# A change to a kernel

A Trainium2 kernel in raw Bass. Each change is traced through the code before it is run; then its result is given, and at the end why.

## The inputs

From the reference program:

~~~python
kernel_name = 'mk_adaln_ffn_d1_seqx_r2_fff9f0'
~~~

The reference program's inputs, by name, type and shape:

~~~text
x: float32 [4, 1024, 512]
cond_256: float32 [4, 128]
L0_cond_q_right: float32 [4, 128]
L0_cond_spectral_gate: float32 [1, 1, 1, 128]
L0_ffn_gate_w: float32 [8, 512]
L0_ffn_fc1_w: float32 [8, 2048, 512]
L0_ffn_fc1_b: float32 [8, 1, 2048]
L0_ffn_fc2_w: float32 [8, 2048, 512]
L0_ffn_fc2_b: float32 [8, 1, 512]
~~~

## The kernel

This version passes the check below. Parts that the changes do not touch are left out, as marked.

~~~python
from contextlib import ExitStack
import concourse.bass as bass
from concourse import mybir
F32 = mybir.dt.float32
F32R = mybir.dt.float32r
I32 = mybir.dt.int32
BF16 = mybir.dt.bfloat16
ACT = mybir.ActivationFunctionType
ALU = mybir.AluOpType
X = mybir.AxisListType.X
ds = bass.ds
P = 128
def program(nc, x, cond, q_right, spectral, gate_w, fc1_w, fc1_b, fc2_w, fc2_b, out):
    B, S, D = x.shape
    E, H, _ = fc1_w.shape
    TOKENS = B * S
    TOPK = 2
    CAP = TOPK * (TOKENS // E)
    Q = D // P
    TJ = TOKENS // P
    HT = H // P
    SLAB = 512
    SB = SLAB // P
    BLOCKS = E * CAP // P
    GROUPS = HT // 2
    STEPS = 2 * HT
    UNIT = SLAB // 2
# ... lines 28 to 37 left out
    NOWHERE = 1 << 20
    RECORD = 16
    A22, A11, A12, S1, S2, S3, S4 = range(7)
# ... lines 41 to 47 stand in the diff
    PHASE2 = (13, 14, 15, 12) + tuple(range(12))
    VERSIONS = STEPS - KEPT
    x_rows = x.rearrange("b s d -> (b s) d")
# ... lines 51 to 59 left out
    with ctx:
        def sb(name, shape, dt=F32, where=ctx):
            return where.enter_context(nc.sbuf_tensor(name, shape, dt))
        def sem(name):
            return ctx.enter_context(nc.semaphore(name))
        ident = sb("ident", [P, P])
        rot = sb("rot", [P, Q, Q])
        b1T = sb("b1T", [P, E * HT])
# ... lines 68 to 75 left out
        w1c_hi = sb("w1c_hi", [P, 2, 7, 2 * P], F32R)
        w1c_lo = sb("w1c_lo", [P, 2, 7, 2 * P], F32R)
# ... lines 78 to 96 left out
        before = sb("before", [P, P], where=early)
# ... lines 98 to 138 left out
        yc_hi = sb("yc_hi", [P, 7, 2, SLAB], F32R)
        yc_lo = sb("yc_lo", [P, 7, 2, SLAB], F32R)
        w2_hi = sb("w2_hi", [P, 3, D], F32R)
        w2_lo = sb("w2_lo", [P, 3, D], F32R)
        h1 = sb("h1", [P, HT, SLAB])
        yfull = sb("yfull", [P, Q, 2 * SLAB])
        h_hi = sb("h_hi", [P, 3, SLAB], F32R)
        h_lo = sb("h_lo", [P, 3, SLAB], F32R)
        s2 = sb("s2", [P, SLAB])
        s3 = sb("s3", [P, SLAB])
        x_blk = sb("x_blk", [P, 4, D])
        x_turned = sb("x_turned", [P, SB, Q, P])
        rows = sb("rows", [P, SB, D])
# ... lines 152 to 159 stand in the diff
        hp = ps[:, 4:6, :]
        wp_all = ps[:, 6, :]
        xp_all = ps[:, 7, :]
        xth = ps[:, :, :].rearrange("p a (b n) -> p (a b) n", b=2)
        logits_hl = xp_all.rearrange("p (j a e) -> p j a e", a=2, e=E)
        ahead_ps = hp[:, 0, 0:TOPK * E]
        token_ps = [bank[:, 256:256 + 2 * NB].rearrange("p (a n) -> p a n", a=2) for bank in (hp[:, 1, :], wp_all)]
# ... lines 167 to 177 left out
        small_T, b1_T, b1_kept = sem("small_T"), sem("b1_T"), sem("b1_kept")
# ... lines 179 to 188 left out
        hots_ready, hots_used, slots_ready = sem("hots_ready"), sem("hots_used"), sem("slots_ready")
        tables_ready, signs_ready = sem("tables_ready"), sem("signs_ready")
        dve_chain = sem("dve_chain")
        w1_T, w1_sums, w1_hi_ready, w1_ready = sem("w1_T"), sem("w1_sums"), sem("w1_hi_ready"), sem("w1_ready")
        w2_hi_ready, w2_ready = sem("w2_hi_ready"), sem("w2_ready")
        w1a_hi_ready, w1a_ready = sem("w1a_hi_ready"), sem("w1a_ready")
        blk_in = [sem(f"blk_in{c}") for c in range(2)]
# ... lines 196 to 202 stand in the diff
        p5_done, p6_done, p7_done = sem("p5_done"), sem("p6_done"), sem("p7_done")
        c11_seeded, s2_ready, s3_ready = sem("c11_seeded"), sem("s2_ready"), sem("s3_ready")
        c12_done, c21_kept, c22_done = sem("c12_done"), sem("c21_kept"), sem("c22_done")
        h_hi_ready, h_ready = sem("h_hi_ready"), sem("h_ready")
        bits_set, eo_seeded = sem("bits_set"), sem("eo_seeded")
        fc2_step, eo_done = sem("fc2_step"), sem("eo_done")
        rows_in, b2_in, rows_out = sem("rows_in"), sem("b2_in"), sem("rows_out")
        sums_ready = sem("sums_ready")
        def rotated_by(e, t, n):
            return 6 * t + n if e == 0 else 6 * e + 6 + 3 * t + n
        def y_ready(e, slot):
            return 7 * e + (NEXT_ORDER if e else FIRST_ORDER).index(slot) + 1
        def version(N):
            e, n = N // STEPS, N % STEPS
            return e * VERSIONS + (n if n < HT else n - KEPT)
        def last_step(v):
            e, n = v // VERSIONS, v % VERSIONS
            return e * STEPS + (n if n < HT - KEPT else n + KEPT)
        def load_cut(eng, to, rows_128, arrived):
            cut = rows_128.rearrange("(hq r) (k dq c) -> dq r k hq c", r=BLK, k=Q, c=BLK)
# ... lines 223 to 228 stand in the diff
            else:
                eng.wait_ge(fc2_step, (HT - 1) * (N // HT) + N % HT + 1)
        block = ctx.enter_context(nc.Block())
        @block.sync
        def _(sp):
# ... lines 234 to 255 left out
            def cut_x(V):
                sp.wait_ge(cut_out[V % 2], 16 * (V // 2 + 1))
                for bb in range(2):
                    load_cut(sp, x_blk[:, V % 2 * 2 + bb, :], slots_dram[V % 2, bb], cut_in[V % 2])
# ... lines 260 to 272 left out
            for e in range(E):
                last = e == E - 1
                for g in range(GROUPS):
                    G, N = e * GROUPS + g, e * STEPS + 2 * g
                    if e and not last and g == 2:
                        cut_x(4 * e + 3)
                    if e and e < E - 2 and g == 5:
                        cut_x(4 * e + 4)
                    if e and e < E - 2 and g == 6:
# ... lines 282 to 293 stand in the diff
                    N = e * STEPS + HT + tile
                    if tile >= KEPT and version(N) + 3 < E * VERSIONS:
                        load_w2(version(N) + 3)
                    if e == 0 and tile == 6:
                        cut_x(4)
                    if e == 0 and tile == 11:
                        cut_x(5)
# ... lines 301 to 303 left out
        def _(pool):
            chain = [0]
            def link(ins):
                chain[0] += 1
                ins.then_inc(pool_chain, 1)
# ... lines 309 to 314 left out
            for a in range(2):
                for i, j in NEGATIVE[a]:
                    ins = pool.memset(sign[:, a, i, j:j + 1], -1.0)
# ... lines 318 to 370 left out
            def finish_records():
# ... lines 372 to 388 left out
                for k in range(TOPK):
                    ins = pool.tensor_tensor(record_parts[:, k, :, 1], gate_parts[:, 3 + k, :], gate_parts[:, 5, :], ALU.mult)
                ins.then_inc(records_ready, 1)
                pool.wait_ge(records_ready, 1)
            def scatter_records(columns):
                for c in columns:
                    pool.indirect_dma_start(
                        table_dram, bass.IndirectOffsetOnAxis(ap=slot_row[:, c:c + 1], axis=0),
                        records[:, 2 * c:2 * c + RECORD], None, bounds_check=E * CAP - 1, oob_is_err=False).then_inc(records_out, 16)
# ... lines 398 to 403 left out
            def scatter_rows(s):
                for b in range(SB):
                    at = SB * s + b
                    pool.wait_ge(sums_ready, at + 1)
# ... lines 408 to 417 left out
            pool.wait_ge(slots_ready, 2)
            gather_x(0)
            finish_records()
            store_x(0)
            load_b2(0)
# ... lines 423 to 442 stand in the diff
                last = e == E - 1
                if e and not last:
                    bring_x(4 * e + 3)
# ... lines 446 to 453 left out
                pool.wait_ge(h_ready, e * STEPS + HT + SB)
# ... lines 455 to 461 left out
        def _(act):
            act.wait_ge(squares_ready, 1)
            act.activation(nrm[:, 2:4], nrm[:, 0:2], ACT.Sqrt).then_inc(norms_ready, 1)
            def w1_high_parts(G, part):
# ... lines 466 to 468 left out
                else:
                    act.wait_ge(w1_sums, 4 * (G + 1))
                    act.activation(w1c_hi[:, G, 3:7, :], w1t[:, 4:8, :], ACT.Copy).then_inc(w1_hi_ready, 1)
            def keep_logits(g):
# ... lines 473 to 475 left out
                act.activation(logitsT[:, g % 2, :], hp[0:2 * E, g % 2, :], ACT.Copy).then_inc(logitsT_kept, 1)
            for u in range(UNITS):
# ... lines 478 to 480 left out
                act.activation(xT_hi[:, u % XBUF, :], eo[:, u % Q, :], ACT.Copy).then_inc(xT_hi_ready, 1)
                if u % Q == Q - 1 and u >= Q:
                    keep_logits(u // Q - 1)
            keep_logits(CHUNKS - 1)
            w1_high_parts(0, 0)
# ... lines 486 to 492 stand in the diff
            act.activation(ex[:, :, :], dl[:, :, :], ACT.Exp).then_inc(exps_ready, 1)
            act.wait_ge(part_ready, 1)
            for k, (hot_t, hot_q) in enumerate(((hot_t0, hot_q0), (hot_t1, hot_q1))):
                act.wait_ge(hot_t_ready, k + 1)
                act.activation(hot_q[:, :, 1, :, :], hot_t[:, :, :, :], ACT.Copy, scale=part_f[:, :]).then_inc(hots_p_ready, 1)
            act.wait_ge(shifted, 2)
            act.activation(gate_parts[:, 1, :], gate_parts[:, 0, :], ACT.Exp).then_inc(exps_ready, 1)
            def w1_high(G):
                act.wait_ge(w1_sums, 4 * (G + 1))
                if G >= 2:
                    act.wait_ge(p3_done, G - 1)
                act.activation(w1c_hi[:, G % 2, :, :], w1t[:, 1:8, :], ACT.Copy).then_inc(w1_hi_ready, 1)
# ... lines 505 to 510 left out
            def y_high(e, slot, made, src):
                act.wait_ge(rotated, rotated_by(e, 1, 3 if e else 6))
                if made:
                    act.wait_ge(yt_done, 4 * e + made)
                if e:
                    act.wait_ge(p3_done, GROUPS * e)
                act.activation(yc_hi[:, slot, :, :], src, ACT.Copy).then_inc(yc_hi_ready, 1)
            y11, y12 = yfull[:, 0:2, 0:SLAB], yfull[:, 0:2, SLAB:2 * SLAB]
            y21, y22 = yfull[:, 2:4, 0:SLAB], yfull[:, 2:4, SLAB:2 * SLAB]
            def first_term(src, to, parts=range(Q)):
                for i in parts:
                    act.activation(to(i), src, ACT.Copy, scale=rot[:, i, 0:1]).then_inc(y0_done, 1)
            def first_of_slab(e, t, parts):
                act.wait_ge(cut_T, 8 * (e - 1) + 4 * (t + 1))
                act.wait_ge(yc_ready, 7 * e)
                first_term(x_turned[:, :, 0, :],
                           lambda i: yfull[:, i, t * SLAB:(t + 1) * SLAB].rearrange("p (b n) -> p b n", b=SB), parts)
            def running(G):
                return ps[:, 3 * (G % 2), :]
# ... lines 530 to 570 stand in the diff
            act.wait_ge(records_ready, 1)
            for e in range(E):
                last = e == E - 1
                for g in range(GROUPS):
                    G, N = e * GROUPS + g, e * STEPS + 2 * g
                    odd_bias = b1T[:, e * HT + 2 * g + 1:e * HT + 2 * g + 2]
                    if e and g == 0:
                        seed_c11(G)
                    act.wait_ge(p6_done, G + 1)
                    if G:
                        act.wait_ge(c12_done, G)
                    act.activation(s2[:, :], running(G), ACT.Copy).then_inc(s2_ready, 1)
                    if G == 0:
                        y_high(0, T4, 4, y21)
# ... lines 585 to 596 stand in the diff
                        act.wait_ge(h_ready, N - (HT if g == 0 else 0))
                    act.activation(s3[:, :], running(G), ACT.Copy).then_inc(s3_ready, 1)
                    if G == 0:
                        keep_c11(N)
# ... lines 601 to 619 stand in the diff
                        await_step(act, N - 2)
# ... lines 621 to 626 stand in the diff
                        w1_high(G + 2)
                for tile in range(HT):
                    N = e * STEPS + HT + tile
                    if tile == 0:
                        act.wait_ge(c12_done, GROUPS * (e + 1))
                        seed_eo(2 * e + 1, 2)
                        act.wait_ge(c21_kept, GROUPS * (e + 1))
                        seed_eo(2 * e + 1, 3)
                    await_step(act, N - 3)
                    act.activation(h_hi[:, N % 3, :], h1[:, PHASE2[tile], :], ACT.Relu).then_inc(h_hi_ready, 1)
                    if tile >= KEPT:
                        w2_high(N)
                    if not last:
                        item = tile if e else tile - 1
# ... lines 641 to 659 left out
        def _(dve):
# ... lines 661 to 791 left out
            def make_scores():
                e2, sm, s1, s2_, both = (gate_parts[:, n, :] for n in range(1, 6))
                dve.wait_ge(sums_made, 1)
                dve.wait_ge(exps_ready, 2)
                link(dve.reciprocal(s1, sm))
                link(dve.tensor_tensor(s2_, e2, s1, ALU.mult))
                link(dve.tensor_tensor(both, s1, s2_, ALU.add))
                dve.reciprocal(both, both).then_inc(scores_ready, 1)
# ... lines 800 to 812 left out
            def w1_low(G):
                dve.wait_ge(w1_hi_ready, G + 1)
                dve.tensor_tensor(w1c_lo[:, G % 2, :, :], w1t[:, 1:8, :], w1c_hi[:, G % 2, :, :].bitcast(F32),
                                  ALU.subtract).then_inc(w1_ready, 1)
# ... lines 817 to 821 left out
            y11, y12 = yfull[:, 0:2, 0:SLAB], yfull[:, 0:2, SLAB:2 * SLAB]
            y21, y22 = yfull[:, 2:4, 0:SLAB], yfull[:, 2:4, SLAB:2 * SLAB]
            def y_sum(e, n):
# ... lines 825 to 835 stand in the diff
                    dve.tensor_tensor(y12, y22, y12 if e else ps[:, 4:6, :], ALU.subtract).then_inc(yt_done, 1)
                if n == 3:
                    dve.wait_ge(yt_done, 4 * e + 2)
                    dve.wait_ge(yc_ready, y_ready(e, B21))
                    dve.tensor_tensor(y21, y21, y11, ALU.subtract).then_inc(yt_done, 1)
            def y_low(e, slot, src):
                dve.wait_ge(yc_hi_ready, y_ready(e, slot))
                dve.tensor_tensor(yc_lo[:, slot, :, :], src, yc_hi[:, slot, :, :].bitcast(F32), ALU.subtract
                                  ).then_inc(yc_ready, 1)
            def turn_x(V):
                e, u = V // 4 + 1, V % 4
                if u == 0 and e > 1:
                    dve.wait_ge(rotated, rotated_by(e - 1, 1, 3))
                if u == 1:
                    dve.wait_ge(yc_ready, y_ready(e - 1, T1))
                if u == 2:
                    dve.wait_ge(rotated, rotated_by(e, 0, 3))
                dve.wait_ge(cut_in[V % 2], 2 * W1_DMAS * 16 * (V // 2 + 1))
                for bb in range(2):
# ... lines 855 to 887 stand in the diff
                dve.scalar_tensor_tensor(h_lo[:, N % 3, :], full, 0.0, h_hi[:, N % 3, :].bitcast(F32), ALU.max, ALU.subtract
                                         ).then_inc(h_ready, 1)
            def read_table():
                after = slice(2 * NB, BLOCKS)
                empty = slot_row[:, :].bitcast(F32)
                dve.wait_ge(table_in, 16 * E)
                dve.wait_ge(slots_ready, 2)
                link(dve.tensor_scalar(empty, table[:, :, 0], 0.0, float(SKIP), ALU.is_equal, ALU.mult))
                dve.tensor_scalar(gather_row[:, after], table[:, after, 0], -1.0, 0.0, ALU.add, ALU.max)
                dve.scalar_tensor_tensor(scatter_row[:, :], table[:, :, 0], -1.0, empty, ALU.add, ALU.add
                                         ).then_inc(tables_ready, 1)
            def add_rows(s, blocks):
                dve.wait_ge(rows_in, 16 * SB * (s + 1))
                for b in blocks:
                    at = SB * s + b
                    to = slab_rows[s % 2][:, b, :]
                    dve.wait_ge(eo_done, at + 1)
                    dve.scalar_tensor_tensor(to, ps[:, EO[s % 2] + b, :], table[:, at, 1:2], to, ALU.mult, ALU.add
                                             ).then_inc(sums_ready, 1)
# ... lines 907 to 922 stand in the diff
            y_low(0, T1, t1)
            y_sum(0, 3)
            y_low(0, T3, y12)
            y_low(0, T4, y21)
            y_low(0, B22, y22)
            dve.wait_ge(b1_kept, 1)
            dve.wait_ge(records_ready, 1)
# ... lines 930 to 941 stand in the diff
                dve.wait_ge(c21_kept, N // STEPS * GROUPS + N % STEPS // 2 + 1)
                dve.tensor_tensor(h_lo[:, N % 3, :], s3[:, :], h_hi[:, N % 3, :].bitcast(F32), ALU.subtract
                                  ).then_inc(h_ready, 1)
            def turn_and_sum(G):
                turn_w1(G)
                sum_w1(G, 0)
                sum_w1(G, 1)
# ... lines 949 to 955 stand in the diff
            w2_low(1)
            low_of_c21(1)
            turn_and_sum(2)
            for e in range(E):
                last = e == E - 1
                for g in range(GROUPS):
                    G, N = e * GROUPS + g, e * STEPS + 2 * g
                    if G == 0:
# ... lines 964 to 1006 stand in the diff
                    if tile >= KEPT:
                        w2_low(N)
                    item = tile if e else tile - 1
                    if not last:
                        if tile == (0 if e else HT - 1) and e < E - 2:
                            turn_x(4 * e + 4)
# ... lines 1013 to 1024 left out
                        if item == 9:
                            y_low(e + 1, B21, y21)
                        if item == 10:
                            y_sum(e + 1, 3)
                        if item == 11:
                            y_low(e + 1, T3, y12)
                        if item == 12:
# ... lines 1032 to 1040 stand in the diff
        def _(pe):
            pe.wait_ge(consts_ready, 1)
            pe.wait_ge(small_in, 48)
            pe.wait_ge(gw_in, 16)
            pe.transpose(small_ps, small[0:9, :], ident[0:9, 0:9])
            for q in range(Q):
                ins = pe.transpose(gw_ps[:, q * E:(q + 1) * E], gw_nat[:, q * P:(q + 1) * P], ident[0:E, 0:E])
            ins.then_inc(small_T, 1)
            def take_logits(u):
                bank = hp[0:2 * E, (u // Q) % 2, :]
# ... lines 1051 to 1055 left out
                pe.matmul(bank, grot_hl[:, q, :], xT_lo[:, u % XBUF, :], start=False, stop=(q == Q - 1)).then_inc(xT_used, 1)
            def turn_logits(g):
                pe.wait_ge(logitsT_kept, g + 1)
                for t in range(XC):
                    at = (g * XC + t) * 2 * E
                    ins = pe.transpose(xp_all[:, at:at + 2 * E], logitsT[:, g % 2, t * P:(t + 1) * P],
                                       ident[0:2 * E, 0:2 * E])
                ins.then_inc(logits_T, 1)
            for u in range(UNITS + LAG):
                if u < UNITS:
# ... lines 1066 to 1069 left out
                    for t in range(XC):
                        ins = pe.transpose(eo[:, u % Q, t * P:(t + 1) * P],
# ... lines 1072 to 1086 left out
            def find_tokens(k, parts, before_k):
                hot_b, hot_q = ((hot_b0, hot_q0), (hot_b1, hot_q1))[k]
                pe.wait_ge(hots_p_ready, k + 1)
                for part in range(parts):
                    pe.wait_ge(hots_ready, before_k + part + 1)
                    for j in range(part * TJ // parts, (part + 1) * TJ // parts):
                        ins = pe.matmul(token_ps[k], hot_b[:, j // 2, :, j % 2], hot_q[:, j // 2, :, :, j % 2],
                                        start=(j == 0), stop=(j == TJ - 1))
                ins.then_inc(hots_used, 1)
# ... lines 1096 to 1101 stand in the diff
            find_tokens(1, 2, 4)
            idle(3)
            for b in range(2 * SB):
                if 0 < b < 2 * SB - 2:
                    idle(3)
                pe.wait_ge(x0_in[b], 16)
                if b == 2 * SB - 2:
                    pe.wait_ge(slots_ready, 2)
# ... lines 1110 to 1123 stand in the diff
                    hi, lo = w1c_hi[:, par, o, rows_], w1c_lo[:, par, o, rows_]
                    pe.matmul(bank, hi, yc_hi[:, y, q, :], start=first and q == 0, stop=False, skip_group_check=True)
                    pe.matmul(bank, hi, yc_lo[:, y, q, :], start=False, stop=False, skip_group_check=True)
                    ins = pe.matmul(bank, lo, yc_hi[:, y, q, :], start=False, stop=last and q == 1, skip_group_check=True)
                ins.then_inc(done, 1)
            def fc2(N):
# ... lines 1130 to 1132 left out
                pe.wait_ge(h_hi_ready, N + 1)
                pe.wait_ge(w2_hi_ready, v + 1)
                if tile == HT - 1:
                    pe.wait_ge(h_ready, N + 1)
                    pe.wait_ge(w2_ready, v + 1)
                    for b in range(SB):
# ... lines 1139 to 1141 left out
                        ins = pe.matmul(eo_s[:, b, :], h_lo[:, c, blk], w2_hi[:, w, :], start=False, stop=True, skip_group_check=True)
# ... lines 1143 to 1154 left out
                for b in range(SB):
                    blk = slice(b * P, (b + 1) * P)
                    ins = pe.matmul(eo_s[:, b, :], h_hi[:, c, blk], w2_lo[:, w, :], start=False, stop=False, skip_group_check=True)
                ins.then_inc(fc2_step, 1)
            def fc2_end(N):
                eo_s = ps[:, EO[1]:EO[1] + SB, :]
                for b in range(SB):
                    blk = slice(b * P, (b + 1) * P)
                    for n in range(N, N + 3):
                        c, w = n % 3, version(n) % 3
                        if b == 0:
                            pe.wait_ge(w2_ready, version(n) + 1)
                            pe.wait_ge(h_ready, n + 1)
                        pe.matmul(eo_s[:, b, :], h_hi[:, c, blk], w2_hi[:, w, :], start=False, stop=False, skip_group_check=True)
                        pe.matmul(eo_s[:, b, :], h_hi[:, c, blk], w2_lo[:, w, :], start=False, stop=False, skip_group_check=True)
                        ins = pe.matmul(eo_s[:, b, :], h_lo[:, c, blk], w2_hi[:, w, :], start=False, stop=n == N + 2,
                                        skip_group_check=True)
# ... lines 1172 to 1196 stand in the diff
                    pe.wait_ge(yc_ready, y_ready(G // GROUPS, B21))
                pe.wait_ge(c11_seeded, G + 1)
                product(A12, B21, G % 2, ps[:, BANK_C11, :], False, True, p2_done)
            def p5(G):
# ... lines 1201 to 1242 stand in the diff
                        pe.wait_ge(yc_ready, y_ready(e, T4))
                    pe.wait_ge(s3_ready, G + 1)
                    product(A22, T4, par, bank, False, True, p4_done)
                    if g == 0:
                        pe.wait_ge(yc_ready, y_ready(e, B22))
                    pe.wait_ge(c22_done, G + 1)
# ... lines 1249 to 1274 left out
~~~

## The check

Each version is built for the chip and then run in the instruction-level simulator with its race detector on. The run must end, and the outputs must be finite and agree with the reference within bounds. A version can fail by a data race, a semaphore race, a deadlock, NaN or inf, wrong values, a read of memory that it has not written, or a refusal by the build. The simulator fills memory that was never written with NaN and refuses most reads of bytes that still belong to an earlier tile.

## Change 1, to the kernel above

~~~diff
--- before.py
+++ after.py
@@ -41,7 +41,8 @@
     B11, B21, T2, T3, T1, T4, B22 = range(7)
     FIRST_ORDER = (B11, B21, T2, T1, T3, T4, B22)
     NEXT_ORDER = (B11, T1, T2, B21, T3, T4, B22)
-    BANK_C11, BANK_P5 = 1, 2
+    BANK_C11, BANK_P5, BANK_FIRST = 1, 2, 7
+    BANK_UPPER, BANK_THIRD = (0, 1), 2
     EO = (4, 0)
     ROWS1 = 12
     KEPT = 3
@@ -152,8 +153,10 @@
         b2_bc = sb("b2_bc", [P, D])
         x0_rows = h1[:, 0:2 * SB, :]
         t1 = x_turned[:, 2:4, :, :].rearrange("p b q n -> p (b q n)").rearrange("p (k n) -> p k n", k=2)
-        diag = rows[:, 0:2, :].rearrange("p b (k n) -> p (b k) n", n=P)
-        x_upper = x_turned[:, :, :, :].rearrange("p b q n -> p (b q n)").rearrange("p (u j n) -> p u j n", u=2, j=Q)
+        diag = rows[:, 0:3, :].rearrange("p b (k n) -> p (b k) n", n=P)
+        x_kept01 = h1[:, 2 * SB:3 * SB, :].rearrange("p k n -> p (k n)").rearrange("p (u j n) -> p u j n", u=2, j=Q)
+        x_kept23 = x_turned[:, :, :, :].rearrange("p b q n -> p (b q n)").rearrange("p (u j n) -> p u j n", u=2, j=Q)
+        x_unit = [x_kept01[:, 0, :, :], x_kept01[:, 1, :, :], x_kept23[:, 0, :, :], x_kept23[:, 1, :, :]]
         slab_rows = (rows[:, :, :], h1[:, ROWS1:ROWS1 + SB, :])
         ps = ctx.enter_context(nc.psum_tensor("ps", [P, 8, SLAB], F32))
         eo = ps[:, 0:Q, :]
@@ -196,7 +199,8 @@
         cut_out = [sem(f"cut_out{c}") for c in range(2)]
         cut_in = [sem(f"cut_in{c}") for c in range(2)]
         cut_T = sem("cut_T")
-        diag_ready, x_kept, y12_done = sem("diag_ready"), sem("x_kept"), sem("y12_done")
+        diag_ready, x_kept, turned_by_pe = sem("diag_ready"), sem("x_kept"), sem("turned_by_pe")
+        upper_kept = sem("upper_kept")
         x_T, y0_done, rotated = sem("x_T"), sem("y0_done"), sem("rotated")
         yt_done, yc_hi_ready, yc_ready = sem("yt_done"), sem("yc_hi_ready"), sem("yc_ready")
         p1_done, p2_done, p3_done, p4_done = sem("p1_done"), sem("p2_done"), sem("p3_done"), sem("p4_done")
@@ -223,6 +227,10 @@
             for dq in range(W1_DMAS):
                 part = to[dq * BLK:(dq + 1) * BLK, :].rearrange("r (k hq c) -> r k hq c", k=Q, c=BLK)
                 eng.dma_start(part, cut[dq]).then_inc(arrived, 16)
+        def bank_c11(G):
+            return BANK_P5 if G == 1 else BANK_C11
+        def bank_p5(G):
+            return BANK_P5 if G else BANK_FIRST
         def await_step(eng, N):
             if N % HT == HT - 1:
                 eng.wait_ge(eo_done, SB * (N // HT + 1))
@@ -282,12 +290,12 @@
                         cut_x(4 * e + 5)
                     load_w2(version(N) + 3)
                     load_w2(version(N) + 4)
+                    if G == 4:
+                        cut_x(3)
                     if G + 3 < E * GROUPS:
                         load_w1(G + 3)
                     if G == 3:
                         cut_x(2)
-                    if G == 4:
-                        cut_x(3)
                     if G == GROUPS + 1:
                         cut_x(6)
                 for tile in range(HT):
@@ -423,20 +431,20 @@
             gather_x(1)
             scatter_records(range(0, 4))
             store_x(1)
-            scatter_records(range(4, 14))
+            scatter_records(range(4, 24))
             gather_x(2)
-            scatter_records(range(14, 18))
+            scatter_records(range(24, 28))
             store_x(2)
-            scatter_records(range(18, 22))
+            scatter_records(range(28, 31))
             gather_x(3)
-            scatter_records(range(22, 26))
+            scatter_records(range(31, 35))
             store_x(3)
-            scatter_records(range(26, TOPK * TJ))
+            scatter_records(range(35, TOPK * TJ))
             pool.wait_ge(records_out, 16 * TOPK * TJ)
             for e in range(E):
                 pool.dma_start(table[:, NB * e:NB * (e + 1), :],
                                table_dram[CAP * e:CAP * (e + 1), 0:2].rearrange("(p n) a -> p n a", n=NB)).then_inc(table_in, 16)
-            pool.wait_ge(y12_done, 2)
+            pool.wait_ge(turned_by_pe, 4)
             gather_rows(0)
             pool.wait_ge(tables_ready, 1)
             for e in range(E):
@@ -486,7 +494,7 @@
             w1_high_parts(0, 1)
             act.wait_ge(consts_ready, 1)
             act.wait_ge(grot_ready, 1)
-            for k in range(2 * Q):
+            for k in range(3 * Q):
                 ins = act.activation(diag[:, k, :], ident[:, :], ACT.Copy, scale=rot[:, k // Q, k % Q:k % Q + 1])
             ins.then_inc(diag_ready, 1)
             act.wait_ge(shifted, 1)
@@ -530,41 +538,53 @@
             def seed_c11(G):
                 e, g = G // GROUPS, G % GROUPS
                 act.wait_ge(p1_done, G + 1)
-                if g:
+                if G < 2:
+                    act.wait_ge(b1_kept, 1)
+                    act.wait_ge(bits_set, G + 1)
+                elif G == 2:
+                    act.wait_ge(h_ready, 1)
+                elif g:
                     act.wait_ge(h_ready, e * STEPS + 2 * g - 1)
-                elif e:
+                else:
                     act.wait_ge(sums_ready, SB * (2 * e - 1) + BANK_C11 + 1)
-                else:
-                    act.wait_ge(b1_kept, 1)
-                    act.wait_ge(bits_set, 1)
-                act.activation(ps[:, BANK_C11, :], running(G), ACT.Identity, bias=b1T[:, e * HT + 2 * g:e * HT + 2 * g + 1]
+                act.activation(ps[:, bank_c11(G), :], running(G), ACT.Identity, bias=b1T[:, e * HT + 2 * g:e * HT + 2 * g + 1]
                                ).then_inc(c11_seeded, 1)
             def keep_c11(N):
                 act.wait_ge(p2_done, N // STEPS * GROUPS + N % STEPS // 2 + 1)
                 if N >= 3:
                     await_step(act, N - 3)
-                act.activation(h_hi[:, N % 3, :], ps[:, BANK_C11, :], ACT.Relu).then_inc(h_hi_ready, 1)
+                act.activation(h_hi[:, N % 3, :], ps[:, bank_c11(N // STEPS * GROUPS + N % STEPS // 2), :], ACT.Relu
+                               ).then_inc(h_hi_ready, 1)
             def seed_eo(s, b):
                 act.wait_ge(b2_in, 16 * (s // 2 + 1))
                 act.activation(ps[:, EO[s % 2] + b, :], b2_bc[:, :], ACT.Copy).then_inc(eo_seeded, 1)
             act.wait_ge(slots_ready, 1)
             act.wait_ge(out_init, 16 * CHUNKS)
             w1_high_parts(1, 0)
+            def keep_upper(u):
+                act.wait_ge(turned_by_pe, u + 1)
+                act.activation(yfull[:, 0:2, u * UNIT:(u + 1) * UNIT],
+                               ps[:, BANK_UPPER[u], :].rearrange("p (i n) -> p i n", i=2), ACT.Copy).then_inc(upper_kept, 1)
+            act.wait_ge(slots_ready, 2)
             for u in range(4):
                 act.wait_ge(x_T, 2 * (u + 1))
-                if u < 2:
-                    first_term(xth[:, 4 * u, :], lambda i: yfull[:, i, u * UNIT:(u + 1) * UNIT])
-                else:
-                    act.activation(x_upper[:, u - 2, :, :].rearrange("p j n -> p (j n)"),
-                                   ps[:, 2 * u:2 * u + 2, :].rearrange("p b n -> p (b n)"), ACT.Copy).then_inc(x_kept, 1)
-                    act.wait_ge(x_kept, u - 1)
-                    first_term(x_upper[:, u - 2, 0, :], lambda i: yfull[:, i, u * UNIT:(u + 1) * UNIT], (2, 3))
+                act.activation(x_unit[u].rearrange("p j n -> p (j n)"),
+                               ps[:, 2 * u:2 * u + 2, :].rearrange("p b n -> p (b n)"), ACT.Copy).then_inc(x_kept, 1)
+                act.wait_ge(x_kept, u + 1)
+                first_term(x_unit[u][:, 0, :], lambda i: yfull[:, i, u * UNIT:(u + 1) * UNIT], (2, 3) if u < 2 else (3,))
                 if u == 0:
                     w1_high_parts(1, 1)
+                if u == 1:
+                    keep_upper(0)
+            keep_upper(1)
+            act.wait_ge(upper_kept, 2)
+            act.activation(yc_hi[:, B11, :, :], y11, ACT.Copy).then_inc(yc_hi_ready, 1)
             act.wait_ge(rotated, rotated_by(0, 0, 6))
-            act.activation(yc_hi[:, B11, :, :], y11, ACT.Copy).then_inc(yc_hi_ready, 1)
             act.activation(yc_hi[:, B21, :, :], y21, ACT.Copy).then_inc(yc_hi_ready, 1)
+            act.wait_ge(turned_by_pe, 4)
+            act.activation(yfull[:, 2, SLAB:2 * SLAB], ps[:, BANK_THIRD, :], ACT.Copy).then_inc(upper_kept, 1)
             seed_c11(0)
+            seed_c11(1)
             y_high(0, T2, 2, y11)
             y_high(0, T1, 1, t1)
             y_high(0, T3, 3, y12)
@@ -585,12 +605,12 @@
                         y_high(0, B22, 0, y22)
                     if G:
                         keep_c11(N)
-                    slab = {1 if e else 2: 0, 5 if e else 6: 1}.get(g)
+                    slab = {1 if e else 3: 0, 5 if e else 6: 1}.get(g)
                     if last:
                         slab = None
                     if G:
                         w2_high(N)
-                    if slab is not None:
+                    if slab is not None and G != 3:
                         first_of_slab(e + 1, slab, (0, 1))
                     act.wait_ge(p7_done, G + 1)
                     if G:
@@ -601,19 +621,20 @@
                         w2_high(N)
                     w2_high(N + 1)
                     if slab is not None:
-                        first_of_slab(e + 1, slab, (2, 3))
+                        first_of_slab(e + 1, slab, range(Q) if G == 3 else (2, 3))
                     if G == 1:
                         w1_high(G + 1)
                     elif g < GROUPS - 1:
-                        seed_c11(G + 1)
+                        if G:
+                            seed_c11(G + 1)
                     else:
                         act.wait_ge(c21_kept, G)
                         seed_eo(2 * e + 1, 0)
                         act.wait_ge(h_ready, N + 1)
                         seed_eo(2 * e + 1, 1)
                     if G == 0:
-                        act.wait_ge(bits_set, 2)
-                        for b in range(SB):
+                        act.wait_ge(bits_set, 3)
+                        for b in range(SB - 1):
                             seed_eo(0, b)
                     act.wait_ge(p4_done, G + 1)
                     if N >= 2:
@@ -621,6 +642,9 @@
                     act.activation(h_hi[:, (N + 1) % 3, :], running(G), ACT.Relu, bias=odd_bias).then_inc(h_hi_ready, 1)
                     act.wait_ge(c22_done, G + 1)
                     act.activation(s3[:, :], running(G), ACT.Relu, bias=odd_bias).then_inc(c21_kept, 1)
+                    if G == 0:
+                        act.wait_ge(c12_done, 1)
+                        seed_eo(0, SB - 1)
                     if G == 1:
                         seed_c11(G + 1)
                     if G and G + 2 < E * GROUPS:
@@ -825,11 +849,13 @@
                 if n == 0:
                     dve.wait_ge(rotated, rotated_by(e, 1, 3 if e else 6))
                     if e == 0:
-                        dve.wait_ge(y12_done, 2)
+                        dve.wait_ge(turned_by_pe, 4)
                     dve.tensor_tensor(t1, y12 if e else ps[:, 4:6, :], y11, ALU.subtract).then_inc(yt_done, 1)
                 if n == 1:
                     dve.wait_ge(yt_done, 4 * e + 1)
                     dve.wait_ge(yc_ready, y_ready(e, B11))
+                    if e == 0:
+                        dve.wait_ge(upper_kept, 3)
                     dve.tensor_tensor(y11, y22, t1, ALU.subtract).then_inc(yt_done, 1)
                 if n == 2:
                     dve.wait_ge(yt_done, 4 * e + 1)
@@ -855,33 +881,23 @@
                     dve.transpose(x_turned[:, 2 * (u % 2) + bb, :, :].rearrange("p q n -> p (q n)"),
                                   x_blk[:, V % 2 * 2 + bb, :]).then_inc(cut_T, 1)
             def rotate(e, t, j):
-                dve.wait_ge(y0_done, 12 + 8 * (e - 1) + 4 * (t + 1))
+                dve.wait_ge(y0_done, 6 + 8 * (e - 1) + 4 * (t + 1))
                 if j > 1:
                     dve.wait_ge(rotated, rotated_by(e, t, j - 1))
                 for i in range(Q):
                     y = yfull[:, i, t * SLAB:(t + 1) * SLAB].rearrange("p (b n) -> p b n", b=SB)
                     ins = dve.scalar_tensor_tensor(y, x_turned[:, :, j, :], rot[:, i, j:j + 1], y, ALU.mult, ALU.add)
                 ins.then_inc(rotated, 1)
-            def rotate_ps(u):
-                for n, j in enumerate((2, 3, 1)):
-                    if n:
-                        dve.wait_ge(rotated, 3 * u + n)
-                    for i in range(Q):
-                        if n == 0:
-                            dve.wait_ge(y0_done, Q * u + i + 1)
-                        y = yfull[:, i, u * UNIT:(u + 1) * UNIT]
-                        ins = dve.scalar_tensor_tensor(y, xth[:, 4 * u + j, :], rot[:, i, j:j + 1], y, ALU.mult, ALU.add)
-                    ins.then_inc(rotated, 1)
-            def rotate_half(u):
-                dve.wait_ge(x_kept, u - 1)
+            def rotate_lower(u):
+                dve.wait_ge(x_kept, u + 1)
                 for n, j in enumerate((1, 2, 3)):
                     if n:
                         dve.wait_ge(rotated, 3 * u + n)
-                    for i in (2, 3):
+                    for i in (2, 3) if u < 2 else (3,):
                         if n == 0:
-                            dve.wait_ge(y0_done, 4 + 2 * u + i - 1)
+                            dve.wait_ge(y0_done, 2 * u + i - 1 if u < 2 else u + 3)
                         y = yfull[:, i, u * UNIT:(u + 1) * UNIT]
-                        ins = dve.scalar_tensor_tensor(y, x_upper[:, u - 2, j, :], rot[:, i, j:j + 1], y, ALU.mult, ALU.add)
+                        ins = dve.scalar_tensor_tensor(y, x_unit[u][:, j, :], rot[:, i, j:j + 1], y, ALU.mult, ALU.add)
                     ins.then_inc(rotated, 1)
             def low_of(N, full):
                 dve.wait_ge(h_hi_ready, N + 1)
@@ -907,16 +923,14 @@
             turn_w1(1)
             read_slots(1)
             sum_w1(1, 0)
-            make_scores()
             sum_w1(1, 1)
             sum_w1(1, 2)
+            make_scores()
             w1_low_parts(1, 0)
-            rotate_ps(0)
-            rotate_ps(1)
-            rotate_half(2)
+            for u in range(4):
+                rotate_lower(u)
             y_low(0, B11, y11)
             y_low(0, B21, y21)
-            rotate_half(3)
             for n in range(3):
                 y_sum(0, n)
             y_low(0, T2, y11)
@@ -930,12 +944,12 @@
             def keep_c22(G, bias):
                 dve.wait_ge(p5_done, G + 1)
                 dve.wait_ge(s3_ready, G + 1)
-                dve.scalar_tensor_tensor(h1[:, 2 * (G % GROUPS) + 1, :], ps[:, BANK_P5, :], bias, s3[:, :],
+                dve.scalar_tensor_tensor(h1[:, 2 * (G % GROUPS) + 1, :], ps[:, bank_p5(G), :], bias, s3[:, :],
                                          ALU.add, ALU.add).then_inc(c22_done, 1)
             def keep_c12(G, bias):
                 dve.wait_ge(p3_done, G + 1)
                 dve.wait_ge(s2_ready, G + 1)
-                dve.scalar_tensor_tensor(h1[:, 2 * (G % GROUPS), :], ps[:, BANK_P5, :], bias, s2[:, :],
+                dve.scalar_tensor_tensor(h1[:, 2 * (G % GROUPS), :], ps[:, bank_p5(G), :], bias, s2[:, :],
                                          ALU.add, ALU.add).then_inc(c12_done, 1)
             def low_of_c21(N):
                 dve.wait_ge(h_hi_ready, N + 1)
@@ -949,7 +963,7 @@
                 sum_w1(G, 2)
             keep_c22(0, b1T[:, 1:2])
             dve.wait_ge(p2_done, 1)
-            low_of(0, ps[:, BANK_C11, :])
+            low_of(0, ps[:, bank_c11(0), :])
             w1_low_parts(1, 1)
             keep_c12(0, b1T[:, 0:1])
             w2_low(0)
@@ -964,43 +978,57 @@
                         continue
                     bias = [b1T[:, e * HT + t:e * HT + t + 1] for t in (2 * g, 2 * g + 1)]
                     dve.wait_ge(p2_done, G + 1)
-                    low_of(N, ps[:, BANK_C11, :])
+                    low_of(N, ps[:, bank_c11(G), :])
                     w2_low(N)
-                    item = g if e else g - 1
-                    if not last:
-                        if e and item == 0:
+                    if e and not last:
+                        if g == 0:
                             turn_x(4 * e + 1)
-                        if 2 <= item <= 3:
-                            rotate(e + 1, 0, item)
-                        if item == 4:
+                        if 2 <= g <= 3:
+                            rotate(e + 1, 0, g)
+                        if g == 4:
                             turn_x(4 * e + 3)
-                        if item >= 6:
-                            rotate(e + 1, 1, item - 4)
+                        if g >= 6:
+                            rotate(e + 1, 1, g - 4)
+                    if e == 0:
+                        if g == 3:
+                            turn_x(1)
+                        if g == 4:
+                            rotate(1, 0, 2)
+                        if g == 5:
+                            turn_x(2)
+                        if g == 7:
+                            rotate(1, 1, 2)
                     if e and 2 * g == ROWS1:
                         dve.wait_ge(rows_out, 16 * SB * 2 * e)
                     keep_c22(G, bias[1])
                     if G == 1:
                         w1_low(G + 1)
                     w2_low(N + 1)
-                    if not last and item == 3:
+                    if e and not last and g == 3:
                         turn_x(4 * e + 2)
-                    if G == 1:
-                        turn_x(0)
+                    if G == 4:
+                        rotate(1, 0, 3)
                     if G + 2 < E * GROUPS:
                         turn_and_sum(G + 2)
                     keep_c12(G, bias[0])
                     low_of_c21(N + 1)
                     if G + 2 < E * GROUPS:
                         w1_low(G + 2)
-                    if G == 1:
-                        turn_x(1)
-                    if not last and item == 1:
+                    if e and not last and g == 1:
                         rotate(e + 1, 0, 1)
-                    if not last and item == 5:
+                    if e and not last and g == 5:
                         rotate(e + 1, 1, 1)
-                    if e == 0 and g == GROUPS - 1:
-                        rotate(1, 1, 3)
-                        read_table()
+                    if e == 0:
+                        if g == 2:
+                            turn_x(0)
+                        if g == 3:
+                            rotate(1, 0, 1)
+                        if g == 5:
+                            turn_x(3)
+                        if g == 6:
+                            rotate(1, 1, 1)
+                        if g == 7:
+                            rotate(1, 1, 3)
                 for tile in range(HT):
                     N = e * STEPS + HT + tile
                     low_of(N, h1[:, PHASE2[tile], :])
@@ -1032,9 +1060,11 @@
                             y_low(e + 1, T4, y21)
                         if item == 13:
                             y_low(e + 1, B22, y22)
-                    if item == 2:
+                    if e == 0 and tile == 4:
+                        read_table()
+                    if tile == (2 if e else 5):
                         add_rows(2 * e, (0, 1))
-                    if item == 3:
+                    if tile == (3 if e else 6):
                         add_rows(2 * e, (2, 3))
                 add_rows(2 * e + 1, range(SB))
         @block.tensor
@@ -1096,6 +1126,19 @@
             def idle(count):
                 for n in range(count):
                     pe.matmul(ps[:, 7, :], w1c_hi[:, 0, A11, 0:P], w1c_hi[:, 0, S1:S3, :], start=True, stop=True)
+            def rotate_upper(u):
+                if u == 0:
+                    pe.wait_ge(diag_ready, 1)
+                pe.wait_ge(x_kept, u + 1)
+                for i in range(2 if u < 2 else 3):
+                    if u < 2:
+                        to = ps[:, BANK_UPPER[u], i * UNIT:(i + 1) * UNIT]
+                    else:
+                        to = ps[:, BANK_THIRD if i == 2 else 4 + i, (u - 2) * UNIT:(u - 1) * UNIT]
+                    for j in range(Q):
+                        ins = pe.matmul(to, diag[:, Q * i + j, :], x_unit[u][:, j, :],
+                                        start=(j == 0), stop=(j == Q - 1), skip_group_check=True)
+                ins.then_inc(turned_by_pe, 1)
             pe.wait_ge(w1_hi_ready, 1)
             find_tokens(0, 4, 0)
             idle(3)
@@ -1110,14 +1153,22 @@
                 for j in range(Q):
                     ins = pe.transpose(xth[:, 4 * (b // 2) + j, b % 2 * P:(b % 2 + 1) * P], x0_rows[:, b, j * P:(j + 1) * P], ident[:, :])
                 ins.then_inc(x_T, 1)
-            pe.wait_ge(diag_ready, 1)
-            for u in range(2):
-                pe.wait_ge(x_kept, u + 1)
-                for i in range(2):
-                    for j in range(Q):
-                        ins = pe.matmul(ps[:, 4 + i, u * UNIT:(u + 1) * UNIT], diag[:, Q * i + j, :], x_upper[:, u, j, :],
-                                        start=(j == 0), stop=(j == Q - 1), skip_group_check=True)
-                ins.then_inc(y12_done, 1)
+                if b in (3, 5):
+                    rotate_upper(b // 2 - 1)
+            rotate_upper(2)
+            rotate_upper(3)
+            def first_product(o, y, par, bank, first, last, done):
+                pe.wait_ge(yc_hi_ready, y_ready(0, y))
+                for q in range(2):
+                    rows_ = slice(q * P, (q + 1) * P)
+                    hi, lo = w1c_hi[:, par, o, rows_], w1c_lo[:, par, o, rows_]
+                    pe.matmul(bank, hi, yc_hi[:, y, q, :], start=first and q == 0, stop=False, skip_group_check=True)
+                    pe.matmul(bank, lo, yc_hi[:, y, q, :], start=False, stop=False, skip_group_check=True)
+                pe.wait_ge(yc_ready, y_ready(0, y))
+                for q in range(2):
+                    hi = w1c_hi[:, par, o, q * P:(q + 1) * P]
+                    ins = pe.matmul(bank, hi, yc_lo[:, y, q, :], start=False, stop=last and q == 1, skip_group_check=True)
+                ins.then_inc(done, 1)
             def product(o, y, par, bank, first, last, done):
                 for q in range(2):
                     rows_ = slice(q * P, (q + 1) * P)
@@ -1172,25 +1223,17 @@
                     ins.then_inc(eo_done, 1)
             def set_bits(banks):
                 for bank in banks:
-                    ins = pe.matmul(ps[:, bank, :], w1c_hi[:, 0, A11, 0:P], yc_hi[:, B11, 0, :], start=True, stop=True)
+                    ins = pe.matmul(ps[:, bank, :], w1c_hi[:, 0, A11, 0:P], w1c_hi[:, 0, S1:S3, :], start=True, stop=True)
                 ins.then_inc(bits_set, 1)
-            def keep_warm(count):
-                for n in range(count):
-                    pe.matmul(ps[:, BANK_P5, :], w1c_hi[:, 0, A11, 0:P], yc_hi[:, B11, 0, :], start=True, stop=True)
             def p1(G):
                 e, g = G // GROUPS, G % GROUPS
-                if g == 0:
+                if e and g == 0:
                     pe.wait_ge(yc_ready, y_ready(e, B11))
-                if G <= 1:
-                    pe.wait_ge(w1a_ready, G + 1)
-                else:
-                    pe.wait_ge(w1_ready, G + 1)
+                pe.wait_ge(w1_ready, G + 1)
                 if g >= 2:
                     pe.wait_ge(c21_kept, G - 1)
-                elif e:
+                else:
                     pe.wait_ge(sums_ready, SB * (2 * e - 1) + 3 * g + 1)
-                if G == 0:
-                    set_bits((BANK_C11,))
                 product(A11, B11, G % 2, ps[:, 3 * (G % 2), :], True, False, p1_done)
             def p2(G):
                 if G % GROUPS == 0:
@@ -1201,42 +1244,61 @@
                 e, g = G // GROUPS, G % GROUPS
                 if g == 0:
                     pe.wait_ge(yc_ready, y_ready(e, T1))
-                    if e:
-                        pe.wait_ge(sums_ready, SB * (2 * e - 1) + BANK_P5 + 1)
+                    pe.wait_ge(sums_ready, SB * (2 * e - 1) + BANK_P5 + 1)
                 else:
                     pe.wait_ge(c12_done, G)
+                if G == 1:
+                    pe.wait_ge(h_ready, 3)
                 product(S1, T1, G % 2, ps[:, BANK_P5, :], True, False, p5_done)
+            def begin():
+                pe.wait_ge(w1a_ready, 1)
+                pe.wait_ge(upper_kept, 2)
+                set_bits((BANK_C11,))
+                first_product(A11, B11, 0, ps[:, 0, :], True, False, p1_done)
+                pe.wait_ge(w1a_ready, 2)
+                product(A11, B11, 1, ps[:, 3, :], True, False, p1_done)
+                pe.wait_ge(upper_kept, 3)
+                set_bits((BANK_P5,))
+                pe.wait_ge(c11_seeded, 1)
+                first_product(A12, B21, 0, ps[:, bank_c11(0), :], False, True, p2_done)
+                pe.wait_ge(c11_seeded, 2)
+                product(A12, B21, 1, ps[:, bank_c11(1), :], False, True, p2_done)
+                pe.wait_ge(w1_ready, 1)
+                first_product(S2, T2, 0, ps[:, 0, :], False, False, p6_done)
+                pe.wait_ge(yt_done, 3)
+                set_bits(range(EO[0], BANK_FIRST))
+                first_product(S1, T1, 0, ps[:, bank_p5(0), :], True, False, p5_done)
+                pe.wait_ge(s2_ready, 1)
+                first_product(S3, T3, 0, ps[:, 0, :], False, False, p7_done)
+                pe.wait_ge(s3_ready, 1)
+                first_product(A22, T4, 0, ps[:, 0, :], False, True, p4_done)
+                pe.wait_ge(c22_done, 1)
+                first_product(S4, B22, 0, ps[:, bank_p5(0), :], False, True, p3_done)
+            begin()
             for e in range(E):
-                p1(e * GROUPS)
-                p1(e * GROUPS + 1)
+                if e:
+                    p1(e * GROUPS)
+                    p1(e * GROUPS + 1)
                 for g in range(GROUPS):
                     G, N = e * GROUPS + g, e * STEPS + 2 * g
+                    if G == 0:
+                        continue
                     par, bank = G % 2, ps[:, 3 * (G % 2), :]
-                    if G == 0:
-                        pe.wait_ge(w1_ready, 1)
-                        p2(G)
-                        pe.wait_ge(rotated, rotated_by(0, 1, 6))
-                        pe.wait_ge(yt_done, 3)
-                        set_bits(range(EO[0], EO[0] + SB))
-                        keep_warm(1)
                     if g == 0:
                         pe.wait_ge(yc_ready, y_ready(e, T2))
                     pe.wait_ge(c11_seeded, G + 1)
                     if G == 1:
                         pe.wait_ge(w1_ready, 2)
                     product(S2, T2, par, bank, False, False, p6_done)
-                    if G:
+                    if G > 1:
                         p2(G)
                     if g:
                         fc2(N - 2)
-                    if G == 0:
-                        p5(G)
                     if g == 0:
                         pe.wait_ge(yc_ready, y_ready(e, T3))
                     pe.wait_ge(s2_ready, G + 1)
                     product(S3, T3, par, bank, False, False, p7_done)
-                    if G:
-                        p5(G)
+                    p5(G)
                     if g < GROUPS - 1 and g and G > 1:
                         p1(G + 1)
                     if g == 0:
~~~

### Trace

1. The hunks, in order.
- Constants: BANK_FIRST=7, BANK_UPPER=(0,1), BANK_THIRD=2.
- Views: `diag` grows to rows[0:3]. `x_kept01` is new in h1[8:12], and `x_kept23` is all of x_turned.
- Semaphores: `turned_by_pe` replaces `y12_done`; `upper_kept` is new.
- `bank_c11` gives bank 2 for G=1, else 1. `bank_p5` gives bank 7 for G=0, else 2.
- Sync: `cut_x(3)` moves before `load_w1`.
- Pool: new scatter ranges; wait on `turned_by_pe` 4.
- ACT: 12 diagonals, copies of all four x units, `keep_upper`, copy of the third row, early `seed_c11(1)`, later slab terms, fourth output seed deferred.
- DVE: `rotate_lower`, new `y0_done` counts, `make_scores` later, new places for turn_x, rotate, read_table, add_rows.
- PE: `rotate_upper`, `first_product`, `begin`; group 0 leaves the loop.

2. Shapes. h1[8:12] holds 4*512 = 2048 = 2*4*256 elements; x_turned holds the other two units. rows[0:3] gives 12 blocks of 128, matching `3 * Q`. `x0_rows` is h1[0:8], disjoint from x_kept01. Both banks of unit u (2u, 2u+1) are copied as 1024 elements into one unit of 4*256. All agree.

3. PSUM during the rotations: can `rotate_upper` overwrite unread transposes? u=0 writes bank 0 after `x_kept` 1, whose ACT copy read banks 0 and 1. u=1 writes bank 1 after `x_kept` 2. u=2 writes banks 4, 5 and half of 2 after `x_kept` 3; units 1 and 2 have left those banks. u=3 writes the other halves after `x_kept` 4. Its start=True clears bits, not data (the Trainium skill's PSUM page), and the first halves are complete. The idle matmuls write bank 7 only for b<6, before unit 3. Closed by `pe.wait_ge(x_kept, u + 1)`.

4. Can PE and ACT block each other here? At b=3 PE signals x_T=4, then waits x_kept 1, which needs only x_T 2. ACT at u=1 gets x_T 4, then `keep_upper(0)` waits turned_by_pe 1, which PE reaches. b=5 repeats this with x_kept 2. Units 2 and 3 need x_T 6 and 8. ACT's new slots_ready 2 wait depends on find_tokens(1), earlier in the PE stream. No cycle.

5. `y0_done`: units give 2, 2, 1, 1, total 6. `rotate_lower` waits 1,2 / 3,4 / 5 / 6. Later `rotate` waits 6+4=10 and 6+8=14 for expert 1, matching four terms per slab. `rotated` gains 3 per unit, 12 in all, as rotated_by(0,1,6)=12 expects.

6. Who writes each part of y? y11 comes from banks 0 and 1 through keep_upper, y21 from rotate_lower(0,1). y12 stays in banks 4,5. y22 row 2 is the third copy; row 3 is rotate_lower(2,3). `y_sum(0,0)` reads y11 after y_low(B11), which follows yc_hi_ready 1, itself after `act.wait_ge(upper_kept, 2)`. `y_sum(0,1)` waits upper_kept 3 before reading y22. ACT reads its own y22 write for B22 only after y_high(T2) waited yt_done 2, which follows upper_kept 3. t1 covers x_unit[3]; its write waits turned_by_pe 4, and the other readers are covered by rotated and y0_done.

7. `begin` against the banks and bits. set_bits on bank 1 and p1(0) in bank 0 follow upper_kept 2. Bank 3 was released by x_kept 2. set_bits on bank 2 follows upper_kept 3. bits_set then reads 2, and seed_c11(0) and (1) ask 1 and 2. The p2 products wait c11_seeded 1 and 2, so they accumulate on seeds with bits set. Their operands S1:S3 for set_bits were ready at PE's earlier w1_hi_ready 1.

8. Is bank 2 safe between C11 of group 1 and p5(1)? ACT's keep_c11(2) reads it, then DVE's low_of(2), which waits h_hi_ready 3 and makes h_ready 3. `if G == 1: pe.wait_ge(h_ready, 3)` orders p5(1) after both. Bank 1 for group 2: seed_c11(2) waits h_ready 1, the end of low_of(0). Its bits remain set.

9. Bank 7: p5(0) starts after x_kept 4; keep_c22(0) and p3(0) are ordered by `c22_done`; keep_c12(0) ends at c12_done 1, and only then `seed_eo(0, SB - 1)` writes it. The start=True product set the whole bank's bits. set_bits(4..6) waits yt_done 3, after both DVE reads of banks 4,5, and makes bits_set 3 for the other three seeds. fc2(0) is issued at G=1, after p3(0), so the late seed makes no cycle.

10. Group 0 chain in `begin`: PE p1 → ACT seeds → p2 → p6. ACT reaches y_high(T2,T1,T3), then p6_done 1 and s2. yc_ready targets are 1,2,3,4,5,6,7 in FIRST_ORDER. p7 follows s2_ready, p4 follows s3_ready, p3 follows c22_done. DVE's y_low calls end before keep_c22(0), which needs p5 and s3. No wait points backward.

11. Prefetch of expert 1. turn_x(0) ends g=2, turn_x(1) is in g=3, ACT's first slab waits cut_T 4 in G=3 after s3, so keep_c22(3) is not held by it. rotate steps run at g=3,4,4. turn_x(2) at g=5 waits rotated 15, just reached. turn_x(3) ends g=5; ACT's slab 1 at G=6 waits cut_T 8. Then rotate at 6,7,7. Old yfull contents are released by yc_ready 7.

12. Can cut_x overwrite x_blk before its turn? cut_x(2) stands after load_w2(10) at sync G=3, cut_x(3) after load_w2(12) at G=4. Loads begin at version 3 inside the loop, so a three-slot staging would tie them to w2_low(7) and w2_low(9), behind turn_x(0) and turn_x(1). The load's own waits are left out, so this argument rests on that slot arithmetic.

13. Scatter ranges 0,4,24,28,31,35,end are contiguous; is the end at least 35? The slabs give CAP=1024, thus TOKENS=512E and TOPK*TJ=8E. logits_hl views 512 columns as j*2*E with one j per token block, 4E, so a full bank gives E=8 and 64 columns. The total 16*64 is met once each.

14. read_table at tile 4 precedes add_rows at tiles 5 and 6, so `table` has its wait. Pool's gather_rows(0) precedes tables_ready, hence rows_in does not depend on the moved step. gather_rows(0) overwrites diag only after turned_by_pe 4. An ACT seed waiting sums_ready before tile 6 could cycle, but ACT's remaining tile lines are left out.

15. Early allocations may share bytes with h1[8:12] and rows[2]. Their layout is left out; the added `act.wait_ge(slots_ready, 2)` precedes the h1 copy. make_scores only moves behind sums that do not use its result.

16. The riskiest new access is bank 2 serving the third row, C11 of group 1 and p5(1) in turn; upper_kept 3, c11_seeded 2 and h_ready 3 order it. No printed line leads to a fault. Residual risk lies in hidden aliasing and in the hidden ACT phase-two seeds. The forecast is a pass.

Verdict before the run: it passes the check (chance of passing: 75 in 100).

### Result

The version passed the check.

## Why change 1 passed

A near version failed with a data race:

~~~text
RaceCondition: Single-core race (core 0)
READ(yc_hi) without proper synchronization with prior op WRITE(yc_hi) which is Activation instruction #74, but this READ is only synchronized with Activation instructions through #73.
Prior Instruction I-2683 : ACT Activation wait:S[upper_kept]>=2 out=[dt.float32r@yc_hi_set:[[7168, 128], [1, 1024]]] in=[dt.float32@yfull_set:[[4096, 128], [1024, 2], [1, 512]], 0, 1, 0] func=ActivationFunctionType.Copy  update:S[yc_hi_ready]++1
[cut]
~~~

From that version to this one:

~~~diff
--- before.py
+++ after.py
@@ -1224,5 +1224,5 @@
             def set_bits(banks):
                 for bank in banks:
-                    ins = pe.matmul(ps[:, bank, :], w1c_hi[:, 0, A11, 0:P], yc_hi[:, B11, 0, :], start=True, stop=True)
+                    ins = pe.matmul(ps[:, bank, :], w1c_hi[:, 0, A11, 0:P], w1c_hi[:, 0, S1:S3, :], start=True, stop=True)
                 ins.then_inc(bits_set, 1)
             def p1(G):
~~~

The easiest place to break was the start of `begin()`. PE passes `pe.wait_ge(w1a_ready, 1)` and `pe.wait_ge(upper_kept, 2)`, then issues `set_bits((BANK_C11,))`. The B11 wait, `pe.wait_ge(yc_hi_ready, y_ready(0, y))`, comes only afterwards, inside `first_product`.

The passing `set_bits` streams `w1c_hi[:, 0, S1:S3, :]`. PE's earlier `pe.wait_ge(w1_hi_ready, 1)` covers that part, and `w1a_ready` 1 likely covers A11; the line that makes it is left out. The product's values do not matter, because the seed overwrites them.

The near version streamed `yc_hi[:, B11, 0, :]`. Its message names ACT instruction I-2683, the Copy that waits `upper_kept>=2`, writes 1024 elements per partition of `yc_hi` and updates `yc_hi_ready`. That is the B11 copy. PE was synchronized only through #73, likely `keep_upper(1)`, the instruction before it. The part of the message shown does not print the reader. The streamed operand of `set_bits` is the only line that differs, and the later `set_bits` calls follow the B11 wait in `first_product`, so the reader is the matmul of the first `set_bits` call.

The rule comes from the message and code: `upper_kept` 2 proves that the PSUM copies ended, not that the ACT copy which waits on it ended. A chip run of the near version: not run.

The trace in hindsight. The forecast was right. Step 7 decided it: "Their operands S1:S3 for set_bits were ready at PE's earlier w1_hi_ready 1." It left A11, the stationary operand, without a line.

Recounted: `y0_done` 2+2+1+1 = 6, then 10 and 14; `rotated` 12, then 15; `h_ready` 3 after `low_of(2)`; 64 scatters if E=8.

Step 12 rested on a guessed three-slot staging, step 13 on the logits groups of the token blocks filling their bank exactly, which no printed line states. Steps 14 and 15 rested on left-out ACT and allocation lines. The pass settles these doubts for the simulated run only.

To carry over. When a PE start sequence is moved ahead of its usual waits, check for each operand of even a throwaway bit-setting matmul what proves its own last writer complete; a semaphore that the writer itself waits on is not enough.
